# A change to a kernel

A Trainium2 kernel in raw Bass. Each change is traced through the code before it is run; then its result is given, and at the end why.

## The inputs

From the reference program:

~~~python
kernel_name = 'mk_adaln_ffn_d1_seqx_r4_7a4c13'
~~~

The reference program's inputs, by name, type and shape:

~~~text
x: float32 [32, 256, 256]
fside_BxSxS_0: float32 [32, 256, 256]
itok_B_0_5: int32 [32]
L0_cond_braak_embed: float32 [6, 256]
L0_ffn_norm_w: float32 [256]
L0_ffn_w1: float32 [1024, 256]
L0_ffn_w3: float32 [1024, 256]
L0_ffn_w2: float32 [256, 1024]
L0_ffn_gate_w: float32 [8, 256]
L0_ffn_a1: float32 [8, 16, 256]
L0_ffn_b1: float32 [8, 1024, 16]
L0_ffn_a3: float32 [8, 16, 256]
L0_ffn_b3: float32 [8, 1024, 16]
L0_ffn_a2: float32 [8, 16, 1024]
L0_ffn_b2: float32 [8, 256, 16]
~~~

## The kernel

This version passes the check below. Parts that the changes do not touch are left out, as marked.

~~~python
from contextlib import ExitStack
import concourse.bass as bass
from concourse import mybir
from concourse.alu_op_type import AluOpType as ALU
F32 = mybir.dt.float32
F32R = mybir.dt.float32r
BF16 = mybir.dt.bfloat16
I32 = mybir.dt.int32
ACT = mybir.ActivationFunctionType
AXIS = mybir.AxisListType
P = 128
BATCH, S, D = 32, 256, 256
F, E, R = 1024, 8, 16
STAGES = 6
ER = E * R
SC = S // P
DC = D // P
FC = F // P
TILE = 512
KT = TILE // P
TILES = BATCH * S // TILE
COLS = BATCH * SC
SCALING = 32.0 / 16.0
EPS = 1e-06
RING = 4
GROUP = 4
GCOLS = GROUP * SC
RSQRT_SEED = float(0x5F3759DF)
def adaln_moe_ffn(nc, x, side, itok, embed, norm_w, w1, w3, w2, gate_w, a1, b1, a3, b3, a2, b2, out):
    ctx = ExitStack()
    with ctx:
        def sem(name):
            return ctx.enter_context(nc.semaphore(name))
        def sems(name, n):
            return [sem(f"{name}{k}") for k in range(n)]
        def sb(stack, name, shape, dt=F32):
            return stack.enter_context(nc.sbuf_tensor(name, shape, dt))
        bank = [ctx.enter_context(nc.psum_tensor(f"bank{k}", [P, 512], F32)) for k in range(8)]
        t_scratch = nc.dram_tensor("t_scratch", [BATCH * P, DC * S], F32, kind="Internal").ap()
        hot_scratch = nc.dram_tensor("hot_scratch", [2, E, COLS, P], BF16, kind="Internal").ap()
        scale_scratch = nc.dram_tensor("scale_scratch", [2, COLS, P], F32, kind="Internal").ap()
        ident = sb(ctx, "ident", [P, P])
# ... lines 43 to 45 left out
        def split(name, shape, stack=ctx):
            return sb(stack, name + "_hi", shape, F32R), sb(stack, name + "_lo", shape, F32R)
        w1T = split("w1T", [P, DC, F])
        w3T = split("w3T", [P, DC, F])
        w2T = split("w2T", [P, FC, D])
# ... lines 51 to 54 left out
        b2T = split("b2T", [ER, D])
# ... lines 56 to 73 left out
        hot_rows = sb(ctx, "hot_rows", [2 * GCOLS * E, P], BF16)
        scale_rows = sb(ctx, "scale_rows", [2 * GCOLS, P])
        gate_in = sb(ctx, "gate_in", [E, D])
        nw = sb(ctx, "nw", [P, DC])
        bias = sb(ctx, "bias", [P, SC, BATCH])
        neg_max = [sb(ctx, f"neg_max{k}", [P, SC]) for k in range(2)]
        early = ExitStack()
        w1_in = sb(early, "w1_in", [P, FC, D])
        w3_in = sb(early, "w3_in", [P, FC, D])
        w2_in = sb(early, "w2_in", [P, DC, F])
        b1_in = sb(early, "b1_in", [P, E, FC * R])
        b3_in = sb(early, "b3_in", [P, E, FC * R])
        b1_by_j = sb(early, "b1_by_j", [P, FC, E, R])
# ... lines 87 to 107 left out
        late = ctx
# ... lines 109 to 125 left out
        s_hi = [sb(late, f"s_hi{k}", [P, TILE], F32R) for k in range(2)]
        s_lo = [sb(late, f"s_lo{k}", [P, TILE], F32R) for k in range(2)]
        br_hi = [sb(late, f"br_hi{k}", [P, TILE], F32R) for k in range(2)]
        br_lo = [sb(late, f"br_lo{k}", [P, TILE], F32R) for k in range(2)]
        z_a = sb(late, "z_a", [ER, TILE])
        z_b = sb(late, "z_b", [ER, TILE])
        z_hi = sb(late, "z_hi", [ER, TILE], F32R)
        z_lo = sb(late, "z_lo", [ER, TILE], F32R)
        yT = sb(late, "yT", [P, DC, TILE])
        y_scaled = sb(late, "y_scaled", [P, KT // 2, D])
        rt = [sb(late, f"rt{k}", [P, KT]) for k in range(2)]
        x_out = [sb(late, f"x_out{k}", [P, KT, D]) for k in range(2)]
        const_ready = sem("const_ready")
        stage_loaded = sem("stage_loaded")
        gate_loaded = sem("gate_loaded")
        a13_loaded = sem("a13_loaded")
        w1_loaded = sem("w1_loaded")
# ... lines 143 to 202 left out
        act_b_ready = sem("act_b_ready")
# ... lines 204 to 208 left out
        down_done = sem("down_done")
        z_in_ready = sem("z_in_ready")
        z_a_ready = sem("z_a_ready")
        z_b_ready = sem("z_b_ready")
        z_ready = sem("z_ready")
        z_hi_ready = sem("z_hi_ready")
        z_lo_ready = sem("z_lo_ready")
        y_ready = sem("y_ready")
        y0_copied = sem("y0_copied")
        y1_copied = sem("y1_copied")
        yT_ready = sem("yT_ready")
        y_scaled_ready = sem("y_scaled_ready")
        out_a_ready = sem("out_a_ready")
        out_b_ready = sem("out_b_ready")
        block = ctx.enter_context(nc.Block())
        def f32(ap):
            return ap.bitcast(F32)
        jobs = []
        def nw_at(c):
            return nw[:, c:c + 1]
# ... lines 229 to 233 left out
        for src, dst in ((w1_in, w1T), (w3_in, w3T)):
# ... lines 235 to 239 left out
        B_JOB = len(jobs)
        for src, dst in ((b1_by_j, b1T), (b3_by_j, b3T)):
# ... lines 242 to 259 left out
        JOBS = len(jobs)
        JOBS_PER_STEP = 2
        JOB_STEPS = range(JOBS // JOBS_PER_STEP)
        B_STEPS = range(2, 4)
        A13_JOB, W1_JOB, W3_JOB = 0, 1, 5
        B_LOADS, STAGE_LOADS, GATE_LOADS, A13_LOADS, B2_LOADS = 2, 2, 2, 2, 2
        ROUTE_STEP = JOB_STEPS[-1] + 1
        TILE_LOADS = 16 * 5
        def jobs_of(c):
            return range(JOBS_PER_STEP * c, JOBS_PER_STEP * (c + 1))
        qT_bank, kT_bank, score_bank, probT_bank, o_bank, gate_bank, row_bank, bias_bank = bank
        w_bank = bank[6:8]
        GATE_STRIDE = 16
        ROWS_STEP = ROUTE_STEP + 10
        TILE_STEPS = range(ROWS_STEP + 1, ROWS_STEP + 7)
        T0_STEPS = range(28, 30)
        def group_in(c):
            return c // 2 + 1
        ROUTE_TILES = range(0, TILES - 2, 2)
        def chunk_no(c, j=0):
            return FC * c + j
        h1_bank, h3_bank = (bank[0], bank[2]), (bank[1], bank[3])
        y_bank, sa_bank, ba_bank = (bank[4], bank[5]), bank[6], bank[7]
# ... lines 283 to 296 left out
            def store(c):
                sp.wait_ge(oT_copied, c + 1)
                sp.dma_start(t_scratch[bass.ds(P * c, P), :], oT[c % 2][:, :]
                             ).then_inc(t_stored[c % 2], 16)
            def store_rows(r):
                sp.wait_ge(rows_copied, r + 1)
                cols = bass.ds(GCOLS * r, GCOLS)
                sp.dma_start(hot_scratch[:, :, cols].rearrange("w e c n -> (w e) c n"), hot_rows[:, :]
                             ).then_inc(rows_stored, 16)
                sp.dma_start(scale_scratch[:, cols], scale_rows[:, :]).then_inc(rows_stored, 16)
            def step(c):
                load(c + 3)
                store(c - 1)
# ... lines 310 to 329 left out
            def load_t(c):
                par = c % 2
                sp.dma_start(t_in[par][:, :, :, :].rearrange("p b c s -> p b (c s)"),
                             t_seqs[bass.ds(2 * c, 2)].rearrange("b p n -> p b n")
                             ).then_inc(tile_loaded[par], 16)
            def load_masks(c):
                par, cols = c % 2, bass.ds(KT * c, KT)
                for w, dst in enumerate((mask1, mask_d)):
                    rows = hot_scratch[w, :, cols].rearrange("e k n -> e (k n)").unsqueeze(1)
                    sp.dma_start(dst[par][:, :], rows.to_broadcast([E, R, TILE])).then_inc(tile_loaded[par], 16)
            def load_scales(c):
                par, cols = c % 2, bass.ds(KT * c, KT)
                for w, dst in enumerate((rho, rstd)):
                    row = scale_scratch[w, cols].rearrange("k n -> (k n)")
                    sp.dma_start(dst[par][:, :], row.partition_broadcast(P)).then_inc(tile_loaded[par], 16)
            def load_tile(c):
                sp.wait_ge(z_lo_ready, c - 1)
                load_t(c)
                sp.wait_ge(rows_stored, 32 * (c // 2 + 1))
                load_masks(c)
                load_scales(c)
# ... lines 351 to 369 left out
            def load_x(c):
                sp.dma_start(x_out[c % 2][:, :, :],
                             x_rows[bass.ds(KT * c, KT)].rearrange("k p d -> p k d")
                             ).then_inc(x_loaded[c % 2], 16)
            def store_out(c):
                half = KT // 2
                for ready, k in ((out_a_ready, 0), (out_b_ready, half)):
                    sp.wait_ge(ready, c + 1)
                    sp.dma_start(out_rows[bass.ds(KT * c + k, half)].rearrange("k p d -> p k d"),
                                 x_out[c % 2][:, k:k + half, :]).then_inc(out_stored[c % 2], 16)
            def stored(c):
                sp.wait_ge(out_stored[c % 2], 32 * (c // 2 + 1))
# ... lines 382 to 393 left out
            def tile(c, routes=False):
                load_tile(c + 1)
                store_out(c - 1)
                stored(c - 1)
                load_x(c + 1)
                if routes:
                    store_rows(group_in(c))
# ... lines 401 to 408 left out
        def _(pool):
# ... lines 410 to 418 left out
            def value_low(c):
                pool.wait_ge(value_hi_ready, c + 1)
                hi, lo = value[c % 2]
                nc.gpsimd.tensor_tensor(lo[:, :, :], kv[c % RING][:, :, :], f32(hi[:, :, :]), ALU.subtract
                                        ).then_inc(value_lo_ready, 1)
            def sum_squares(c):
                pool.wait_ge(oT_squared, c + 1)
                nc.gpsimd.tensor_tensor(sq_sum[c % 2][:, :], oT_sq[c % 2][:, 0:S], oT_sq[c % 2][:, S:2 * S], ALU.add
                                        ).then_inc(sq_summed, 1)
            def step(c):
                value_low(c)
                if c >= 1:
                    sum_squares(c - 1)
            def t_low(c):
                pool.wait_ge(t_hi_ready, c + 1)
                nc.gpsimd.tensor_tensor(t_lo[c % 2][:, :, :], t_scaled[:, :, :], f32(t_hi[c % 2][:, :, :]),
                                        ALU.subtract).then_inc(t_lo_ready, 1)
# ... lines 436 to 445 left out
            def v_low(c, k):
                pool.wait_ge(v_hi_ready, 4 * c + k + 1)
                nc.gpsimd.tensor_tensor(v_lo[k][:, :], v_full[k][:, :], f32(v_hi[k][:, :]),
                                        ALU.subtract).then_inc(v_lo_ready, 1)
            def add_residual(c):
                half = x_out[c % 2][:, KT // 2:KT, :]
                pool.wait_ge(y_scaled_ready, c + 1)
                pool.wait_ge(x_loaded[c % 2], 16 * (c // 2 + 1))
                nc.gpsimd.tensor_tensor(half, y_scaled[:, :, :], half, ALU.add).then_inc(out_b_ready, 1)
            v_low(0, 0)
            v_low(0, 1)
# ... lines 457 to 460 left out
            def tile(c):
                for k in range(4):
                    v_low(c, k)
                add_residual(c - 1)
                t_low(c + 1)
            for c in range(1, TILES - 1):
                tile(c)
            for k in range(4):
                v_low(TILES - 1, k)
            add_residual(TILES - 2)
            add_residual(TILES - 1)
        @block.scalar
        def _(act):
            def weight_high(n):
                act.wait_ge(wT_ready, n + 1)
                for col, cols, hi, lo, scale in jobs[n][1]:
                    last = nc.scalar.activation(hi, w_bank[n % 2][:, col:col + cols], ACT.Copy, scale=scale)
                last.then_inc(w_hi_ready, 1)
            def qk_high(c):
                act.wait_ge(qkT_ready, c + 1)
                nc.scalar.activation(qT[c % 2][0][:, :], qT_bank[:, :], ACT.Copy).then_inc(qT_hi_ready, 1)
                nc.scalar.activation(kT[c % 2][0][:, :], kT_bank[:, :], ACT.Copy).then_inc(kT_hi_ready, 1)
            def value_high(c):
                act.wait_ge(seq_loaded[c % RING], 32 * (c // RING + 1))
                nc.scalar.activation(value[c % 2][0][:, :, :], kv[c % RING][:, :, :], ACT.Copy
                                     ).then_inc(value_hi_ready, 1)
            def exp(c):
                act.wait_ge(max_ready, c + 1)
                for h in range(SC):
                    last = nc.scalar.activation(prob[c % 2][:, h, :], score_bank[:, h * S:(h + 1) * S], ACT.Exp,
                                                bias=neg_max[c % 2][:, h:h + 1],
                                                accum_out=row_sum[c % RING][:, h:h + 1])
                last.then_inc(prob_ready, 1)
            def probT_high(c):
                act.wait_ge(probT_ready, c + 1)
                nc.scalar.activation(probT[c % 2][0][:, :], probT_bank[:, :], ACT.Copy).then_inc(probT_hi_ready, 1)
            def copy_oT(c):
                act.wait_ge(o_ready, c + 1)
                if c >= 2:
                    act.wait_ge(t_stored[c % 2], 16 * (c // 2))
                nc.scalar.activation(oT[c % 2][:, :], o_bank[:, :], ACT.Copy).then_inc(oT_copied, 1)
                nc.scalar.activation(oT_sq[c % 2][:, :], o_bank[:, :], ACT.Square).then_inc(oT_squared, 1)
            def exp_gap(r):
                act.wait_ge(gap_ready, r + 1)
                nc.scalar.activation(scales[:, 0, :], g_t[:, :], ACT.Exp).then_inc(rho_ready, 1)
            def copy_rows(r, src, first=False):
                act.wait_ge(rows_ready, r + 1)
                if not first:
                    act.wait_ge(rows_stored, 32 * r)
                nc.scalar.activation(hot_rows[:, :], src[:, 0:P], ACT.Copy)
                nc.scalar.activation(scale_rows[:, :], src[0:2 * GCOLS, P:2 * P], ACT.Copy).then_inc(rows_copied, 1)
            def step(c, jobs_here=False):
# ... lines 513 to 524 left out
                if jobs_here and c > 0:
                    weight_high(jobs_of(c)[1])
            act.dma_start(itok_in[:, :], itok.partition_broadcast(STAGES)).then_inc(stage_loaded, 16)
            act.dma_start(embed_in[:, :], embed).then_inc(stage_loaded, 16)
            qk_high(0)
            act.wait_ge(gate_wT_ready, 1)
            for c in range(DC):
                last = nc.scalar.activation(gateT[:, c, :], row_bank[:, c * E:(c + 1) * E], ACT.Copy,
# ... lines 533 to 538 left out
            def t_high(c):
                act.wait_ge(t_scaled_ready, c + 1)
                nc.scalar.activation(t_hi[c % 2][:, :, :], t_scaled[:, :, :], ACT.Copy).then_inc(t_hi_ready, 1)
            def v_high(c, k):
                act.wait_ge(v_ready, 4 * c + k + 1)
                nc.scalar.activation(v_hi[k][:, :], v_full[k][:, :], ACT.Copy).then_inc(v_hi_ready, 1)
            def first_silu(c, j):
                act.wait_ge(h1_first, chunk_no(c, j) + 1)
                nc.scalar.activation(silu_a[j % 2][:, :], h1_bank[j % 2][:, :], ACT.Silu).then_inc(silu_a_ready, 1)
            def second_silu(c, j):
                act.wait_ge(h1_second, chunk_no(c, j) + 1)
                nc.scalar.activation(silu_b[:, :], h1_bank[j % 2][:, :], ACT.Silu).then_inc(silu_b_ready, 1)
            def down_high(c, j, buffer_used=True):
                n = chunk_no(c, j)
                if buffer_used:
                    act.wait_ge(down_done, n - 1)
                act.wait_ge(act_s_ready, n + 1)
                nc.scalar.activation(s_hi[j % 2][:, :], act_s[j % 2][:, :], ACT.Copy).then_inc(s_hi_ready, 1)
                act.wait_ge(act_br_ready, n + 1)
                nc.scalar.activation(br_hi[j % 2][:, :], act_br[j % 2][:, :], ACT.Copy).then_inc(br_hi_ready, 1)
            def z_high(c):
                act.wait_ge(z_ready, c + 1)
                nc.scalar.activation(z_hi[:, :], z_a[:, :], ACT.Copy).then_inc(z_hi_ready, 1)
            def copy_y0(c):
                act.wait_ge(y_ready, c + 1)
                nc.scalar.activation(yT[:, 0, :], y_bank[0][:, :], ACT.Copy).then_inc(y0_copied, 1)
            def scale_y(c):
                act.wait_ge(yT_ready, 2 * c + 1)
                act.wait_ge(rt_ready, c + 1)
                for k in range(KT // 2, KT):
                    last = nc.scalar.activation(y_scaled[:, k - KT // 2, :], h3_bank[0][:, (k % 2) * D:(k % 2 + 1) * D],
                                                ACT.Copy, scale=rt[c % 2][:, k:k + 1])
                last.then_inc(y_scaled_ready, 1)
            def act_tile(c, first=False, last=False, routes=False):
                v_high(c, 0)
                v_high(c, 1)
                if first:
                    copy_oT(BATCH - 1)
                else:
                    second_silu(c - 1, FC - 1)
                    act.wait_ge(h3_second, chunk_no(c))
                v_high(c, 2)
                v_high(c, 3)
                if not first:
                    down_high(c - 1, FC - 1)
                first_silu(c, 0)
                for j in range(1, FC):
                    first_silu(c, j)
                    if j == 1 and not first:
                        z_high(c - 1)
                    if j == 2 and not first:
                        copy_y0(c - 1)
                    second_silu(c, j - 1)
                    if j == 3 and not first:
                        scale_y(c - 1)
                    if j == 7 and routes:
                        copy_rows(group_in(c), h1_bank[0])
                    down_high(c, j - 1, buffer_used=not (first and j < 3))
                    if j == 4 and routes:
                        exp_gap(group_in(c))
                    if j == 6 and not last:
                        t_high(c + 1)
            copy_rows(0, row_bank, first=True)
            for c in range(ROWS_STEP, BATCH):
                step(c)
                if c == T0_STEPS[-1]:
                    t_high(0)
            end = TILES - 1
            for c in range(TILES):
                act_tile(c, first=c == 0, last=c == end, routes=c in ROUTE_TILES)
            second_silu(end, FC - 1)
            down_high(end, FC - 1)
            z_high(end)
            copy_y0(end)
            act.wait_ge(out_b_ready, end)
            scale_y(end)
        @block.vector
        def _(dve):
            dve.wait_ge(stage_loaded, 16 * STAGE_LOADS)
            dve.wait_ge(const_ready, 5)
            nc.vector.tensor_copy(itok_f[:, :], itok_in[:, :]).then_inc(stage_ready, 1)
            dve.wait_ge(stage_ready, 1)
# ... lines 621 to 626 left out
            def weight_low(n):
                dve.wait_ge(w_hi_ready, n + 1)
                for col, cols, hi, lo, scale in jobs[n][1]:
                    last = nc.vector.scalar_tensor_tensor(lo, w_bank[n % 2][:, col:col + cols], scale, f32(hi),
                                                          ALU.mult, ALU.subtract)
                last.then_inc(w_lo_ready, 1)
            def add_bias(c, buffer_used=True):
                if buffer_used:
                    dve.wait_ge(qkT_ready, c - 1)
# ... lines 636 to 640 left out
            def qk_low(c):
                dve.wait_ge(qT_hi_ready, c + 1)
                nc.vector.tensor_tensor(qT[c % 2][1][:, :], qT_bank[:, :], f32(qT[c % 2][0][:, :]), ALU.subtract)
                dve.wait_ge(kT_hi_ready, c + 1)
                nc.vector.tensor_tensor(kT[c % 2][1][:, :], kT_bank[:, :], f32(kT[c % 2][0][:, :]), ALU.subtract
                                        ).then_inc(qkT_lo_ready, 1)
            def row_max(c):
                dve.wait_ge(scores_ready, c + 1)
                nc.vector.tensor_reduce(neg_max[c % 2][:, :], score_bank[:, :].rearrange("p (h t) -> p h t", h=SC),
                                        AXIS.X, ALU.max, negate=True).then_inc(max_ready, 1)
            def probT_low(c):
                dve.wait_ge(probT_hi_ready, c + 1)
                nc.vector.tensor_tensor(probT[c % 2][1][:, :], probT_bank[:, :], f32(probT[c % 2][0][:, :]),
                                        ALU.subtract).then_inc(probT_lo_ready, 1)
# ... lines 655 to 666 left out
            ROUTE_OPS = 30
            def link(r, k, ins):
                ins.then_inc(route_chain, 1)
                dve.wait_ge(route_chain, ROUTE_OPS * r + k)
            def bcast(ap):
                return ap.unsqueeze(2).to_broadcast([P, GCOLS, E])
            rank = rank_key[:, :].unsqueeze(1).to_broadcast([P, GCOLS, E])
            def pick_best(r, k, best):
                link(r, k, nc.vector.tensor_reduce(best[:, :], g_logits[:, :, :], AXIS.X, ALU.max))
                link(r, k + 1, nc.vector.tensor_tensor(g_key[:, :, :], g_logits[:, :, :], bcast(best[:, :]), ALU.is_equal))
            def pick_hot(r, k, hot):
                link(r, k, nc.vector.tensor_tensor(g_key[:, :, :], g_key[:, :, :], rank, ALU.mult))
                link(r, k + 1, nc.vector.tensor_reduce(g_best[:, :], g_key[:, :, :], AXIS.X, ALU.max))
                link(r, k + 2, nc.vector.tensor_tensor(hot[:, :, :], g_key[:, :, :], bcast(g_best[:, :]), ALU.is_equal))
            def route_copy(r):
                cols = bass.ds(GCOLS * r, GCOLS)
                dve.wait_ge(gate_read, GROUP * r + GROUP)
                link(r, 1, nc.vector.tensor_scalar(g_logits[:, :, :], logits[:, cols, :], 1.0, None, ALU.mult))
                link(r, 2, nc.vector.tensor_scalar(g_z[:, :], mean_sq[:, cols], 1.0, None, ALU.mult))
                pick_best(r, 3, g_top1)
            def route_hot1(r):
                pick_hot(r, 5, g_hot1)
            def route_rest(r):
                link(r, 8, nc.vector.scalar_tensor_tensor(g_logits[:, :, :], g_hot1[:, :, :], -3.0e38,
                                                          g_logits[:, :, :], ALU.mult, ALU.add))
                pick_best(r, 9, g_top2)
            def route_hot2(r):
                pick_hot(r, 11, g_hot2)
            def route_hots(r, first=False):
                if not first:
                    dve.wait_ge(rows_ready, r)
                link(r, 14, nc.vector.tensor_copy(hots[:, 0].rearrange("p e c -> p c e"), g_hot1[:, :, :]))
                link(r, 15, nc.vector.tensor_tensor(hots[:, 1].rearrange("p e c -> p c e"), g_hot2[:, :, :], g_hot1[:, :, :], ALU.subtract))
            def route_first(r):
                route_copy(r)
                route_hot1(r)
            def route_second(r):
                route_rest(r)
                route_hot2(r)
                route_hots(r)
            def newton(r, n):
                target = scales[:, 1] if n == 2 else g_y[:, :]
                link(r, 18 + 3 * n, nc.vector.tensor_tensor(g_t[:, :], g_y[:, :], g_y[:, :], ALU.mult))
                link(r, 19 + 3 * n, nc.vector.scalar_tensor_tensor(g_t[:, :], g_t[:, :], -0.5, g_z[:, :],
                                                                   ALU.mult, ALU.mult))
                link(r, 20 + 3 * n, nc.vector.scalar_tensor_tensor(target, g_t[:, :], 1.5, g_y[:, :],
                                                                   ALU.add, ALU.mult))
            def rsqrt_seed(r):
                y_bits, z_bits = g_y[:, :].bitcast(I32), g_z[:, :].bitcast(I32)
                link(r, 16, nc.vector.tensor_scalar(y_bits, z_bits, 1, None, ALU.logical_shift_right))
                link(r, 17, nc.vector.tensor_scalar(y_bits, y_bits, -1.0, RSQRT_SEED, ALU.mult, ALU.add))
            def route_rstd(r):
                rsqrt_seed(r)
                for n in range(3):
                    newton(r, n)
            def route_gap(r):
                link(r, 27, nc.vector.tensor_tensor(g_t[:, :], g_top2[:, :], g_top1[:, :], ALU.subtract))
                nc.vector.tensor_tensor(g_t[:, :], g_t[:, :], scales[:, 1], ALU.mult).then_inc(gap_ready, 1)
            def route_weight(r):
                dve.wait_ge(rho_ready, r + 1)
                link(r, 28, nc.vector.tensor_scalar(g_y[:, :], scales[:, 0], 1.0, None, ALU.add))
                link(r, 29, nc.vector.reciprocal(g_y[:, :], g_y[:, :]))
                link(r, 30, nc.vector.tensor_scalar(w_first[:, bass.ds(GCOLS * r, GCOLS)], g_y[:, :], 1.0, None, ALU.mult))
            def scale_t(c, dc):
                ins = nc.vector.tensor_tensor(t_scaled[:, dc, :].rearrange("p (b s) -> p b s", b=2),
                                              t_in[c % 2][:, :, dc, :],
                                              rstd[c % 2][:, :].rearrange("p (b s) -> p b s", b=2), ALU.mult)
                if dc == DC - 1:
                    ins.then_inc(t_scaled_ready, 1)
            def wait_tile(c, buffer_used=True):
                dve.wait_ge(tile_loaded[c % 2], TILE_LOADS * (c // 2 + 1))
                if buffer_used:
                    dve.wait_ge(t_lo_ready, c)
            def load_weight(c, buffer_used=True):
                if buffer_used:
                    dve.wait_ge(out_a_ready, c - 1)
                    dve.wait_ge(y_scaled_ready, c - 1)
                nc.vector.tensor_scalar(rt[c % 2][:, :], w_first[:, bass.ds(KT * c, KT)], 1.0, None,
                                        ALU.mult).then_inc(rt_ready, 1)
# ... lines 746 to 791 left out
            qk_low(0)
            def mask_u(c, first=False):
                dve.wait_ge(u_ready, c + 1)
                if first:
                    dve.wait_ge(value_lo_ready, BATCH)
                else:
                    dve.wait_ge(v_lo_ready, 4 * c)
                for k in range(4):
                    u = (h1_bank[0], h3_bank[0])[k % 2]
                    m = (mask1, mask_d)[k // 2][c % 2]
                    nc.vector.tensor_tensor(v_full[k][:, :], u[:, :], m[:, :], ALU.mult).then_inc(v_ready, 1)
            def first_act(c, j):
                dve.wait_ge(h3_first, chunk_no(c, j) + 1)
                dve.wait_ge(silu_a_ready, chunk_no(c, j) + 1)
                nc.vector.tensor_tensor(act_a[j % 2][:, :], silu_a[j % 2][:, :], h3_bank[j % 2][:, :], ALU.mult
                                        ).then_inc(act_a_ready, 1)
            def second_act(c, j):
                n = chunk_no(c, j)
                dve.wait_ge(h3_second, n + 1)
                dve.wait_ge(silu_b_ready, n + 1)
                nc.vector.tensor_tensor(act_b[:, :], silu_b[:, :], h3_bank[j % 2][:, :], ALU.mult
                                        ).then_inc(act_b_ready, 1)
                dve.wait_ge(act_b_ready, n + 1)
                nc.vector.tensor_tensor(act_br[j % 2][:, :], act_b[:, :], rho[c % 2][:, :], ALU.mult
                                        ).then_inc(act_br_ready, 1)
                dve.wait_ge(act_br_ready, n + 1)
                dve.wait_ge(act_a_ready, n + 1)
                nc.vector.tensor_tensor(act_s[j % 2][:, :], act_a[j % 2][:, :], act_br[j % 2][:, :], ALU.add
                                        ).then_inc(act_s_ready, 1)
            def down_low(c, j):
                n = chunk_no(c, j)
                dve.wait_ge(s_hi_ready, n + 1)
                nc.vector.tensor_tensor(s_lo[j % 2][:, :], act_s[j % 2][:, :], f32(s_hi[j % 2][:, :]), ALU.subtract)
                dve.wait_ge(br_hi_ready, n + 1)
                nc.vector.tensor_tensor(br_lo[j % 2][:, :], act_br[j % 2][:, :], f32(br_hi[j % 2][:, :]), ALU.subtract
                                        ).then_inc(down_in_ready, 1)
            def mask_z(c):
                n = c + 1
                dve.wait_ge(z_in_ready, n)
                nc.vector.tensor_tensor(z_b[:, :], ba_bank[:, :], mask_d[c % 2][:, :], ALU.mult).then_inc(z_b_ready, 1)
                nc.vector.tensor_tensor(z_a[:, :], sa_bank[:, :], mask1[c % 2][:, :], ALU.mult).then_inc(z_a_ready, 1)
                dve.wait_ge(z_b_ready, n)
                dve.wait_ge(z_a_ready, n)
                nc.vector.tensor_tensor(z_a[:, :], z_a[:, :], z_b[:, :], ALU.add).then_inc(z_ready, 1)
                dve.wait_ge(z_hi_ready, n)
                nc.vector.tensor_tensor(z_lo[:, :], z_a[:, :], f32(z_hi[:, :]), ALU.subtract).then_inc(z_lo_ready, 1)
            def copy_y1(c):
                dve.wait_ge(y_ready, c + 1)
                nc.vector.tensor_copy(yT[:, 1, :], y_bank[1][:, :]).then_inc(y1_copied, 1)
            def add_residual(c):
                dve.wait_ge(yT_ready, 2 * c + 2)
                dve.wait_ge(x_loaded[c % 2], 16 * (c // 2 + 1))
                for k in range(KT // 2):
                    last = nc.vector.scalar_tensor_tensor(x_out[c % 2][:, k, :], h1_bank[0][:, k * D:(k + 1) * D],
                                                          rt[c % 2][:, k:k + 1], x_out[c % 2][:, k, :],
                                                          ALU.mult, ALU.add)
                last.then_inc(out_a_ready, 1)
            def dve_tile(c, first=False, last=False, routes=False):
                mask_u(c, first)
                if first:
                    keep_gate(BATCH - 2)
                    keep_gate(BATCH - 1)
                else:
                    second_act(c - 1, FC - 1)
                    down_low(c - 1, FC - 1)
                first_act(c, 0)
                for j in range(1, FC):
                    first_act(c, j)
                    if j == 1 and not first:
                        mask_z(c - 1)
                    if j == 2 and not first:
                        copy_y1(c - 1)
                    second_act(c, j - 1)
                    if j == 3 and not first:
                        add_residual(c - 1)
                    if j == 5 and not last:
                        wait_tile(c + 1)
                        scale_t(c + 1, 0)
                        scale_t(c + 1, 1)
                        load_weight(c + 1, buffer_used=not first)
                    down_low(c, j - 1)
                    if j == 2 and routes:
                        route_first(group_in(c))
                    if j == 3 and routes:
                        route_second(group_in(c))
                    if j == 4 and routes:
                        route_rstd(group_in(c))
                        route_gap(group_in(c))
                    if j == 6 and routes:
                        route_weight(group_in(c))
                    if j == 4 and first:
                        for k in range(2):
                            dve.wait_ge(t_stored[k], 16 * BATCH // 2)
            for c in range(BATCH):
                step(c, c in JOB_STEPS)
            end = TILES - 1
            for c in range(TILES):
                dve_tile(c, first=c == 0, last=c == end, routes=c in ROUTE_TILES)
            second_act(end, FC - 1)
            down_low(end, FC - 1)
            mask_z(end)
            copy_y1(end)
            add_residual(end)
        @block.tensor
        def _(pe):
            def product(dst, w, x_parts, start, stop, grouped=True):
                (w_hi, w_lo), (x_hi, x_lo) = w, x_parts
                nc.tensor.matmul(dst, w_hi, x_hi, start=start, stop=False, skip_group_check=not grouped)
                nc.tensor.matmul(dst, w_hi, x_lo, start=False, stop=False, skip_group_check=not grouped)
                return nc.tensor.matmul(dst, w_lo, x_hi, start=False, stop=stop, skip_group_check=not grouped)
            def at(parts, *index):
                return parts[0][index], parts[1][index]
            ALL = slice(None)
# ... lines 905 to 933 left out
            def transpose_seq(src, dst):
                for dc in range(DC):
                    for h in range(SC):
                        last = nc.tensor.transpose(dst[:, dc * S + h * P:dc * S + (h + 1) * P],
                                                   src[:, h, dc * P:(dc + 1) * P], ident[:, :])
                return last
            def transpose_qk(c):
                pe.wait_ge(q_ready, c + 1)
                transpose_seq(q[c % 2], qT_bank)
                transpose_seq(kv[c % RING], kT_bank).then_inc(qkT_ready, 1)
            def first_transpose_qk():
                pe.wait_ge(seq_loaded[0], 32)
                transpose_seq(kv[0], kT_bank)
                pe.wait_ge(q_ready, 1)
                transpose_seq(q[0], qT_bank).then_inc(qkT_ready, 1)
# ... lines 949 to 956 left out
            def transpose_prob(c):
                pe.wait_ge(prob_ready, c + 1)
                for tc in range(SC):
                    for h in range(SC):
                        last = nc.tensor.transpose(probT_bank[:, tc * S + h * P:tc * S + (h + 1) * P],
                                                   prob[c % 2][:, h, tc * P:(tc + 1) * P], ident[:, :])
                last.then_inc(probT_ready, 1)
# ... lines 964 to 972 left out
            def gate(c, first=False):
                if first:
                    pe.wait_ge(gate_w_copied, 1)
                else:
                    pe.wait_ge(gate_read, c)
                pe.wait_ge(oT_copied, c + 1)
                for h in range(SC):
                    for dc in range(DC):
                        nc.tensor.matmul(gate_bank[:, h * GATE_STRIDE:h * GATE_STRIDE + E],
                                         oT[c % 2][:, dc * S + h * P:dc * S + (h + 1) * P],
                                         gateT[:, dc, :], start=(dc == 0), stop=(dc == DC - 1))
                pe.wait_ge(sq_summed, c + 1)
                for h in range(SC):
                    col = h * GATE_STRIDE + E
                    last = nc.tensor.matmul(gate_bank[:, col:col + 1], sq_sum[c % 2][:, h * P:(h + 1) * P],
                                            ones[:, :], start=True, stop=True)
                last.then_inc(gate_ready, 1)
            def transpose_rows(r, dst):
                pe.wait_ge(rho_ready, r + 1)
                nc.tensor.transpose(dst[:, 0:P], hots[:, :, :, :].rearrange("p w e c -> p (w e c)"), ident[:, :])
                nc.tensor.transpose(dst[0:2 * GCOLS, P:2 * P], scales[:, :, :].rearrange("p w c -> p (w c)"),
                                    ident[:, :]).then_inc(rows_ready, 1)
# ... lines 995 to 1028 left out
            def first_expert(c, j):
                f = slice(j * P, (j + 1) * P)
                for wT, bT, dst, k, done in ((w1T, b1T, h1_bank[j % 2], 0, h1_first),
                                             (w3T, b3T, h3_bank[j % 2], 1, h3_first)):
                    for dc in range(DC):
                        product(dst[:, :], at(wT, ALL, dc, f), (t_hi[c % 2][:, dc], t_lo[c % 2][:, dc]), dc == 0, False)
                    if j == 0:
                        pe.wait_ge(v_lo_ready, 4 * c + k + 1)
                    product(dst[:, :], at(bT, ALL, f), (v_hi[k][:, :], v_lo[k][:, :]), False, True).then_inc(done, 1)
            def second_expert(c, j):
                if j == 0:
                    pe.wait_ge(v_lo_ready, 4 * c + 4)
                pe.wait_ge(act_a_ready, chunk_no(c, j) + 1)
                f = slice(j * P, (j + 1) * P)
                for bT, dst, k, done in ((b1T, h1_bank[j % 2], 2, h1_second), (b3T, h3_bank[j % 2], 3, h3_second)):
                    product(dst[:, :], at(bT, ALL, f), (v_hi[k][:, :], v_lo[k][:, :]), False, True, grouped=False
                            ).then_inc(done, 1)
            def down_y(c, j):
                pe.wait_ge(down_in_ready, chunk_no(c, j) + 1)
                for half in range(DC):
                    last = product(y_bank[half][:, :], at(w2T, ALL, j, slice(half * P, (half + 1) * P)),
                                   (s_hi[j % 2][:, :], s_lo[j % 2][:, :]), j == 0, False)
                return last
            def down_z(c, j):
                pe.wait_ge(down_in_ready, chunk_no(c, j) + 1)
                product(sa_bank[:, :], at(a2T, ALL, j), (s_hi[j % 2][:, :], s_lo[j % 2][:, :]), j == 0, j == FC - 1)
                return product(ba_bank[:, :], at(a2T, ALL, j), (br_hi[j % 2][:, :], br_lo[j % 2][:, :]),
                               j == 0, j == FC - 1)
            def finish_y(c):
                pe.wait_ge(z_lo_ready, c + 1)
                for half in range(DC):
                    last = product(y_bank[half][:, :], at(b2T, ALL, slice(half * P, (half + 1) * P)),
                                   (z_hi[:, :], z_lo[:, :]), False, True)
                last.then_inc(y_ready, 1)
            def transpose_y(c):
                for dst, ks in ((h3_bank[0], (2, 3)), (h1_bank[0], (0, 1))):
                    for k in ks:
                        for half in range(DC):
                            col = (k % 2) * D + half * P
                            last = nc.tensor.transpose(dst[:, col:col + P], yT[:, half, k * P:(k + 1) * P], ident[:, :])
                    last.then_inc(yT_ready, 1)
            def wait_y_copied(c):
                pe.wait_ge(y0_copied, c + 1)
                pe.wait_ge(y1_copied, c + 1)
            def pe_tile(c, first=False, routes=False, routed=False):
                n = chunk_no(c)
                if not first:
                    pe.wait_ge(act_b_ready, n - 1)
                if routed:
                    pe.wait_ge(rows_copied, group_in(c) + 1)
                low_rank(c)
                if first:
                    gate(BATCH - 2)
                    attend(BATCH - 1)
                else:
                    second_expert(c - 1, FC - 1)
                    down_y(c - 1, FC - 2)
                    down_z(c - 1, FC - 2).then_inc(down_done, 1)
                pe.wait_ge(v_ready, 4 * c + 4)
                first_expert(c, 0)
                if first:
                    gate(BATCH - 1)
                for j in range(1, FC):
                    if j == 4 and not first:
                        pe.wait_ge(out_a_ready, c)
                        pe.wait_ge(y_scaled_ready, c)
                    elif not (first and j == 1):
                        pe.wait_ge(act_b_ready, n + j - 1)
                    first_expert(c, j)
                    if j == 1 and not first:
                        down_z(c - 1, FC - 1).then_inc(z_in_ready, 1)
                    if j == 2 and not first:
                        finish_y(c - 1)
                    second_expert(c, j - 1)
                    if j == 1 and not first:
                        down_y(c - 1, FC - 1).then_inc(down_done, 1)
                    if j == 2:
                        if first:
                            pe.wait_ge(gate_read, BATCH)
                            pe.wait_ge(rows_copied, 1)
                        down_z(c, 0)
                        if not first:
                            wait_y_copied(c - 1)
                        down_y(c, 0).then_inc(down_done, 1)
                    elif j == 3:
                        down_y(c, 1)
                        if not first:
                            pe.wait_ge(act_b_ready, n + 3)
                            transpose_y(c - 1)
                        down_z(c, 1).then_inc(down_done, 1)
                    elif j >= 4:
                        down_y(c, j - 2)
                        if j == 7 and routes:
                            pe.wait_ge(act_b_ready, n + 7)
                            transpose_rows(group_in(c), h1_bank[0])
                        down_z(c, j - 2).then_inc(down_done, 1)
            end = TILES - 1
            for c in range(TILES):
                pe_tile(c, first=c == 0, routes=c in ROUTE_TILES, routed=c - 1 in ROUTE_TILES)
            second_expert(end, FC - 1)
            down_y(end, FC - 2)
            down_z(end, FC - 2).then_inc(down_done, 1)
            down_z(end, FC - 1).then_inc(z_in_ready, 1)
            down_y(end, FC - 1).then_inc(down_done, 1)
            finish_y(end)
            pe.wait_ge(act_b_ready, chunk_no(end, FC))
            wait_y_copied(end)
            transpose_y(end)
_INS = ['x', 'fside_BxSxS_0', 'itok_B_0_5', 'L0_cond_braak_embed', 'L0_ffn_norm_w', 'L0_ffn_w1', 'L0_ffn_w3',
        'L0_ffn_w2', 'L0_ffn_gate_w', 'L0_ffn_a1', 'L0_ffn_b1', 'L0_ffn_a3', 'L0_ffn_b3', 'L0_ffn_a2', 'L0_ffn_b2']
def kernel(**inputs):
    import numpy as np
    import concourse.bacc as bacc
    from concourse.bass_utils import run_bass_kernel_spmd
    nc = bacc.Bacc("TRN2", target_bir_lowering=False, num_devices=1)
    arrays, args = {}, []
    for name in _INS:
        a = np.ascontiguousarray(inputs[name])
        arrays[f"in_{name}"] = a
        args.append(nc.dram_tensor(f"in_{name}", a.shape, mybir.dt.from_np(a.dtype), kind="ExternalInput").ap())
    args.append(nc.dram_tensor("out_0", (BATCH, S, D), F32, kind="ExternalOutput").ap())
    adaln_moe_ffn(nc, *args)
    r = run_bass_kernel_spmd(nc, [arrays], core_ids=[0])
    return r.results[0]["out_0"]
~~~

## The check

Each version is built for the chip and then run in the instruction-level simulator with its race detector on. The run must end, and the outputs must be finite and agree with the reference within bounds. A version can fail by a data race, a semaphore race, a deadlock, NaN or inf, wrong values, a read of memory that it has not written, or a refusal by the build. The simulator fills memory that was never written with NaN and refuses most reads of bytes that still belong to an earlier tile. The race detector takes semaphore waits and drains, with what follows from them, as order. Queue order serves between TensorE's matmuls and transposes, except in the row-tile case below; on another engine it does not order a compute instruction's write after an earlier compute instruction's read, whatever the distance. It also counts as data races, when nothing orders them, two engines on one PSUM bank and 32-partition quadrant, reads included; two matmuls from different row tiles of one tiling mode into one bank and quadrant; and two Pool instructions in which different Q7 cores both read or both write the same 16 partitions, the cores being counted from each operand's start partition. A wait on an engine's compute instruction covers its earlier compute instructions. Most reads of SBUF or PSUM bytes last written under another tensor's name are refused, padding included.

## Change 1, to the kernel above

~~~diff
--- before.py
+++ after.py
@@ -77,6 +77,7 @@
         nw = sb(ctx, "nw", [P, DC])
         bias = sb(ctx, "bias", [P, SC, BATCH])
         neg_max = [sb(ctx, f"neg_max{k}", [P, SC]) for k in range(2)]
+        rt = [sb(ctx, f"rt{k}", [P, KT]) for k in range(2)]
         early = ExitStack()
         w1_in = sb(early, "w1_in", [P, FC, D])
         w3_in = sb(early, "w3_in", [P, FC, D])
@@ -131,9 +132,7 @@
         z_b = sb(late, "z_b", [ER, TILE])
         z_hi = sb(late, "z_hi", [ER, TILE], F32R)
         z_lo = sb(late, "z_lo", [ER, TILE], F32R)
-        yT = sb(late, "yT", [P, DC, TILE])
         y_scaled = sb(late, "y_scaled", [P, KT // 2, D])
-        rt = [sb(late, f"rt{k}", [P, KT]) for k in range(2)]
         x_out = [sb(late, f"x_out{k}", [P, KT, D]) for k in range(2)]
         const_ready = sem("const_ready")
         stage_loaded = sem("stage_loaded")
@@ -214,9 +213,6 @@
         z_hi_ready = sem("z_hi_ready")
         z_lo_ready = sem("z_lo_ready")
         y_ready = sem("y_ready")
-        y0_copied = sem("y0_copied")
-        y1_copied = sem("y1_copied")
-        yT_ready = sem("yT_ready")
         y_scaled_ready = sem("y_scaled_ready")
         out_a_ready = sem("out_a_ready")
         out_b_ready = sem("out_b_ready")
@@ -468,7 +464,6 @@
             for k in range(4):
                 v_low(TILES - 1, k)
             add_residual(TILES - 2)
-            add_residual(TILES - 1)
         @block.scalar
         def _(act):
             def weight_high(n):
@@ -559,14 +554,11 @@
             def z_high(c):
                 act.wait_ge(z_ready, c + 1)
                 nc.scalar.activation(z_hi[:, :], z_a[:, :], ACT.Copy).then_inc(z_hi_ready, 1)
-            def copy_y0(c):
-                act.wait_ge(y_ready, c + 1)
-                nc.scalar.activation(yT[:, 0, :], y_bank[0][:, :], ACT.Copy).then_inc(y0_copied, 1)
             def scale_y(c):
-                act.wait_ge(yT_ready, 2 * c + 1)
+                act.wait_ge(y_ready, 2 * c + 2)
                 act.wait_ge(rt_ready, c + 1)
                 for k in range(KT // 2, KT):
-                    last = nc.scalar.activation(y_scaled[:, k - KT // 2, :], h3_bank[0][:, (k % 2) * D:(k % 2 + 1) * D],
+                    last = nc.scalar.activation(y_scaled[:, k - KT // 2, :], y_bank[1][:, (k % 2) * D:(k % 2 + 1) * D],
                                                 ACT.Copy, scale=rt[c % 2][:, k:k + 1])
                 last.then_inc(y_scaled_ready, 1)
             def act_tile(c, first=False, last=False, routes=False):
@@ -584,16 +576,14 @@
                 first_silu(c, 0)
                 for j in range(1, FC):
                     first_silu(c, j)
-                    if j == 1 and not first:
-                        z_high(c - 1)
                     if j == 2 and not first:
-                        copy_y0(c - 1)
+                        scale_y(c - 1)
                     second_silu(c, j - 1)
-                    if j == 3 and not first:
-                        scale_y(c - 1)
                     if j == 7 and routes:
                         copy_rows(group_in(c), h1_bank[0])
                     down_high(c, j - 1, buffer_used=not (first and j < 3))
+                    if j == 1 and not first:
+                        z_high(c - 1)
                     if j == 4 and routes:
                         exp_gap(group_in(c))
                     if j == 6 and not last:
@@ -609,9 +599,6 @@
             second_silu(end, FC - 1)
             down_high(end, FC - 1)
             z_high(end)
-            copy_y0(end)
-            act.wait_ge(out_b_ready, end)
-            scale_y(end)
         @block.vector
         def _(dve):
             dve.wait_ge(stage_loaded, 16 * STAGE_LOADS)
@@ -825,9 +812,12 @@
                 dve.wait_ge(br_hi_ready, n + 1)
                 nc.vector.tensor_tensor(br_lo[j % 2][:, :], act_br[j % 2][:, :], f32(br_hi[j % 2][:, :]), ALU.subtract
                                         ).then_inc(down_in_ready, 1)
-            def mask_z(c):
+            def mask_z(c, last=False):
                 n = c + 1
-                dve.wait_ge(z_in_ready, n)
+                if last:
+                    dve.wait_ge(z_in_ready, 1)
+                else:
+                    dve.wait_ge(down_done, chunk_no(c, FC))
                 nc.vector.tensor_tensor(z_b[:, :], ba_bank[:, :], mask_d[c % 2][:, :], ALU.mult).then_inc(z_b_ready, 1)
                 nc.vector.tensor_tensor(z_a[:, :], sa_bank[:, :], mask1[c % 2][:, :], ALU.mult).then_inc(z_a_ready, 1)
                 dve.wait_ge(z_b_ready, n)
@@ -835,17 +825,15 @@
                 nc.vector.tensor_tensor(z_a[:, :], z_a[:, :], z_b[:, :], ALU.add).then_inc(z_ready, 1)
                 dve.wait_ge(z_hi_ready, n)
                 nc.vector.tensor_tensor(z_lo[:, :], z_a[:, :], f32(z_hi[:, :]), ALU.subtract).then_inc(z_lo_ready, 1)
-            def copy_y1(c):
-                dve.wait_ge(y_ready, c + 1)
-                nc.vector.tensor_copy(yT[:, 1, :], y_bank[1][:, :]).then_inc(y1_copied, 1)
-            def add_residual(c):
-                dve.wait_ge(yT_ready, 2 * c + 2)
+            def add_residual(c, half, ready):
+                dve.wait_ge(y_ready, 2 * c + half + 1)
                 dve.wait_ge(x_loaded[c % 2], 16 * (c // 2 + 1))
-                for k in range(KT // 2):
-                    last = nc.vector.scalar_tensor_tensor(x_out[c % 2][:, k, :], h1_bank[0][:, k * D:(k + 1) * D],
+                for h in range(KT // 2):
+                    k = half * KT // 2 + h
+                    last = nc.vector.scalar_tensor_tensor(x_out[c % 2][:, k, :], y_bank[half][:, h * D:(h + 1) * D],
                                                           rt[c % 2][:, k:k + 1], x_out[c % 2][:, k, :],
                                                           ALU.mult, ALU.add)
-                last.then_inc(out_a_ready, 1)
+                last.then_inc(ready, 1)
             def dve_tile(c, first=False, last=False, routes=False):
                 mask_u(c, first)
                 if first:
@@ -857,13 +845,11 @@
                 first_act(c, 0)
                 for j in range(1, FC):
                     first_act(c, j)
+                    if j == 2 and not first:
+                        add_residual(c - 1, 0, out_a_ready)
+                    second_act(c, j - 1)
                     if j == 1 and not first:
                         mask_z(c - 1)
-                    if j == 2 and not first:
-                        copy_y1(c - 1)
-                    second_act(c, j - 1)
-                    if j == 3 and not first:
-                        add_residual(c - 1)
                     if j == 5 and not last:
                         wait_tile(c + 1)
                         scale_t(c + 1, 0)
@@ -889,9 +875,10 @@
                 dve_tile(c, first=c == 0, last=c == end, routes=c in ROUTE_TILES)
             second_act(end, FC - 1)
             down_low(end, FC - 1)
-            mask_z(end)
-            copy_y1(end)
-            add_residual(end)
+            mask_z(end, last=True)
+            add_residual(end, 0, out_a_ready)
+            dve.wait_ge(out_b_ready, end)
+            add_residual(end, 1, out_b_ready)
         @block.tensor
         def _(pe):
             def product(dst, w, x_parts, start, stop, grouped=True):
@@ -1043,11 +1030,13 @@
                 for bT, dst, k, done in ((b1T, h1_bank[j % 2], 2, h1_second), (b3T, h3_bank[j % 2], 3, h3_second)):
                     product(dst[:, :], at(bT, ALL, f), (v_hi[k][:, :], v_lo[k][:, :]), False, True, grouped=False
                             ).then_inc(done, 1)
+            def y_block(k):
+                return y_bank[k // 2][:, k % 2 * D:(k % 2 + 1) * D]
             def down_y(c, j):
                 pe.wait_ge(down_in_ready, chunk_no(c, j) + 1)
-                for half in range(DC):
-                    last = product(y_bank[half][:, :], at(w2T, ALL, j, slice(half * P, (half + 1) * P)),
-                                   (s_hi[j % 2][:, :], s_lo[j % 2][:, :]), j == 0, False)
+                for k in range(KT):
+                    last = product(y_block(k), at((s_hi[j % 2], s_lo[j % 2]), ALL, slice(k * P, (k + 1) * P)),
+                                   at(w2T, ALL, j), j == 0 and k % 2 == 0, False, grouped=False)
                 return last
             def down_z(c, j):
                 pe.wait_ge(down_in_ready, chunk_no(c, j) + 1)
@@ -1056,20 +1045,14 @@
                                j == 0, j == FC - 1)
             def finish_y(c):
                 pe.wait_ge(z_lo_ready, c + 1)
-                for half in range(DC):
-                    last = product(y_bank[half][:, :], at(b2T, ALL, slice(half * P, (half + 1) * P)),
-                                   (z_hi[:, :], z_lo[:, :]), False, True)
-                last.then_inc(y_ready, 1)
-            def transpose_y(c):
-                for dst, ks in ((h3_bank[0], (2, 3)), (h1_bank[0], (0, 1))):
-                    for k in ks:
-                        for half in range(DC):
-                            col = (k % 2) * D + half * P
-                            last = nc.tensor.transpose(dst[:, col:col + P], yT[:, half, k * P:(k + 1) * P], ident[:, :])
-                    last.then_inc(yT_ready, 1)
-            def wait_y_copied(c):
-                pe.wait_ge(y0_copied, c + 1)
-                pe.wait_ge(y1_copied, c + 1)
+                for k in range(KT):
+                    last = product(y_block(k), at((z_hi, z_lo), ALL, slice(k * P, (k + 1) * P)),
+                                   at(b2T, ALL, ALL), False, True, grouped=False)
+                    if k % 2 == 1:
+                        last.then_inc(y_ready, 1)
+            def wait_y_read(c):
+                pe.wait_ge(out_a_ready, c + 1)
+                pe.wait_ge(y_scaled_ready, c + 1)
             def pe_tile(c, first=False, routes=False, routed=False):
                 n = chunk_no(c)
                 if not first:
@@ -1089,32 +1072,25 @@
                 if first:
                     gate(BATCH - 1)
                 for j in range(1, FC):
-                    if j == 4 and not first:
-                        pe.wait_ge(out_a_ready, c)
-                        pe.wait_ge(y_scaled_ready, c)
-                    elif not (first and j == 1):
+                    if not (first and j == 1):
                         pe.wait_ge(act_b_ready, n + j - 1)
                     first_expert(c, j)
-                    if j == 1 and not first:
-                        down_z(c - 1, FC - 1).then_inc(z_in_ready, 1)
                     if j == 2 and not first:
                         finish_y(c - 1)
                     second_expert(c, j - 1)
                     if j == 1 and not first:
-                        down_y(c - 1, FC - 1).then_inc(down_done, 1)
+                        down_y(c - 1, FC - 1)
+                        down_z(c - 1, FC - 1).then_inc(down_done, 1)
                     if j == 2:
                         if first:
                             pe.wait_ge(gate_read, BATCH)
                             pe.wait_ge(rows_copied, 1)
                         down_z(c, 0)
                         if not first:
-                            wait_y_copied(c - 1)
+                            wait_y_read(c - 1)
                         down_y(c, 0).then_inc(down_done, 1)
                     elif j == 3:
                         down_y(c, 1)
-                        if not first:
-                            pe.wait_ge(act_b_ready, n + 3)
-                            transpose_y(c - 1)
                         down_z(c, 1).then_inc(down_done, 1)
                     elif j >= 4:
                         down_y(c, j - 2)
@@ -1131,9 +1107,6 @@
             down_z(end, FC - 1).then_inc(z_in_ready, 1)
             down_y(end, FC - 1).then_inc(down_done, 1)
             finish_y(end)
-            pe.wait_ge(act_b_ready, chunk_no(end, FC))
-            wait_y_copied(end)
-            transpose_y(end)
 _INS = ['x', 'fside_BxSxS_0', 'itok_B_0_5', 'L0_cond_braak_embed', 'L0_ffn_norm_w', 'L0_ffn_w1', 'L0_ffn_w3',
         'L0_ffn_w2', 'L0_ffn_gate_w', 'L0_ffn_a1', 'L0_ffn_b1', 'L0_ffn_a3', 'L0_ffn_b3', 'L0_ffn_a2', 'L0_ffn_b2']
 def kernel(**inputs):
~~~

### Trace

1. Hunks in order.
 - `rt` (two [128,4] F32, 16 bytes per partition each) moves ahead of `early`; `yT` (4096 bytes) goes, so `y_scaled` and `x_out` move down.
 - `y0_copied`, `y1_copied`, `yT_ready` go.
 - Pool drops `add_residual(TILES - 1)`.
 - ACT drops `copy_y0`; `scale_y` waits `y_ready >= 2c+2`, reads `y_bank[1]` (bank 5) and moves to j=2; `z_high` moves behind `down_high` at j=1; the tail loses `scale_y(end)`.
 - DVE: `mask_z` waits `down_done` (last: `z_in_ready`) and moves behind `second_act`; `copy_y1` goes; `add_residual` takes a half, reads bank 4 or 5, moves to j=2; the tail does both halves, the second incrementing `out_b_ready`.
 - PE: `down_y`/`finish_y` make token-major y in `y_block(k)`; `transpose_y` goes; `wait_y_read` appears; the j=4 wait becomes `act_b_ready`; chunk 7 does `down_y` then `down_z`.

2. Shapes and legality. Stationary is `s_hi[j%2][:, 128k:128k+128]`, [128 f, 128 tokens]; moving is `w2T[:, j, :]`, [128 f, 256]. The Trainium skill's tensor-engine page gives `lhsT.T @ rhs`, so the output is [128 tokens, 256], and `y_block(k)` has 256 F32 columns, half a bank. `finish_y`: `z_hi[:, 128k:...]` against `b2T[:, :]`, [128, 256]. All four operand families are F32R. The three split terms keep hi·hi, hi·lo, lo·hi. `half * KT // 2 + h` gives k = 0,1 or 2,3, matching `y_block` and `x_out[:, k, :]`. The transpose was needed only for the former feature-major y, so no layout step is missing.

3. Does the shared bank lose a partial sum? `start` is `j == 0 and k % 2 == 0`. Bank 4: k=0 starts, three matmuls fill columns 0–255; k=1 has no start and writes columns 256–511. The PSUM skill page says `first_mm` clears the whole bank's bits and a later matmul without it overwrites where the bit is clear, with columns tracked separately. So k=1's first matmul overwrites stale data and the next two add. For j=1..7 and `finish_y` there is no start. Bank 5 behaves alike with k=2,3. `grouped=False` sets `skip_group_check` on all of them. Numbers come out whole.

4. `down_done` count. Per tile: j=2 (+1), j=3 (+1), j=4..7 (+4), next tile's head (+1), next tile's j=1 (+1): 8. `mask_z(c-1)` waits 8c, which is exactly the increment on `down_z(c-1, 7)`; for c=1 that is 8. For c=15 the tail has `z_in_ready` incremented once, and `dve.wait_ge(z_in_ready, 1)` matches. `down_high` for chunk n waits n-1; each increment still follows both `down_y` and `down_z` of its chunk, except the final one, which comes after both too. Operand buffers are safe.

5. Deadlock at tile c, j=1? PE waits `act_b_ready >= 8c` (`second_act(c-1,7)`, DVE's head), runs `first_expert(c,1)`, `second_expert(c,0)`, then `down_y`, `down_z(c-1,7)`, needing `down_in_ready >= 8c` from DVE's head. DVE: `first_act(c,1)`, `second_act(c,0)`, `mask_z(c-1)`. ACT: `second_silu(c,0)`, `down_high(c,0)` (needs `down_done >= 8c-1`, given at PE's head, and `act_s_ready` from `second_act(c,0)`), then `z_high(c-1)`. DVE's `z_hi_ready` wait is met by that, and `down_low(c,0)` follows. Nothing waits backward.

6. At j=2: PE `first_expert(c,2)`, `finish_y(c-1)` on `z_lo_ready >= c`; `y_ready` reaches 2c-1 then 2c. DVE does `first_act(c,2)`, then `add_residual(c-1,0,...)`; ACT does `first_silu(c,2)`, then `scale_y(c-1)`. PE meanwhile does `second_expert(c,1)`, `down_z(c,0)` (`down_in_ready >= 8c+1`, from DVE's j=1), then `wait_y_read(c-1)`, satisfied by the two reads. The chain runs forward. At j=3 `down_high(c,2)` needs `down_done >= 8c+1`, given after `down_y(c,0)`.

7. Bank conflicts. `add_residual` half 0 starts at `y_ready` 2c-1, when bank 4 is complete and PE is in bank 5. `scale_y` reads bank 5 after both. PE re-enters banks 4 and 5 only in `down_y(c,0)`, behind `out_a_ready >= c` and `y_scaled_ready >= c`. `mask_z` reads banks 6 and 7; PE's next write there is `down_z(c,0)`, behind `finish_y`'s `z_lo_ready`. In the tail PE is in banks 4 and 5 while DVE reads 6 and 7. No overlap appears.

8. The changed j=4 wait: `first_expert(c,4)` overwrites banks 0 and 2, last read by `second_silu(c,2)` and `second_act(c,2)`. `act_b_ready >= n+3` is that `second_act`, itself behind `silu_b_ready`. It also orders rewrites of `silu_a[0]` and `silu_b`.

9. Write-after-read left by removed waits.
 - `y_scaled`: does `scale_y(c-1)` overrun Pool's `add_residual(c-2)`? Pool issues that before `v_low(c,*)`; PE waits `v_lo_ready >= 4c+4` in `second_expert(c,0)` before `finish_y(c-1)`, and ACT waits `y_ready >= 2c`. A wait on an engine's compute instruction covers its earlier compute instructions, so it is ordered.
 - `z_hi`: ACT saw `y_ready >= 2c` in `scale_y(c-1)` before `z_high(c)`.
 - `z_lo`: DVE saw only 2c-1, while k=2,3 may still read it. The next writer, `mask_z(c)`, waits a later PE increment, which covers them; in the tail `z_in_ready` does.
 - `z_a`, read by DVE's `z_lo` subtraction: `z_lo_ready`, PE, then that same PE increment order the rewrite.
 - `rt`: `load_weight(c+1)` waits both `out_a_ready` and `y_scaled_ready >= c`, covering both readers of tile c-1. DVE's reads follow its write through `down_in_ready`, PE and `y_ready`.
 - Masks: `load_tile(c+1)` waits `z_lo_ready >= c`, after `mask_z(c-1)`.

10. Two engines on `out_b_ready`. Pool increments 15 times (tiles 0–14); DVE increments once, after `dve.wait_ge(out_b_ready, end)` with end=15. The 16th cannot come before the 15th, so SP's waits each have one meaning. DVE's half 1 waits `y_ready >= 32` (2×16) and `x_loaded`; nothing else writes `x_out[1][:, 2:4]` there. Nothing in the printed lines waits for `y_scaled_ready` 16.

11. Layout. Late tensors shrink by about 4 KiB and the early part grows 32 bytes before padding; the total cannot be formed. `rt` no longer shares bytes with `early`. `y_scaled` is first written in tile 1, long after DVE's `t_stored` waits. The first `load_x` calls for the shifted `x_out` are in omitted lines, so their order against earlier users of those bytes cannot be read here.

12. Weighing: counts, banks and reuse all close. The riskiest new access is k=1's matmul without start in a bank that k=0 cleared, closed by `j == 0 and k % 2 == 0` together with `wait_y_read`. The residual doubt is the shifted `x_out`. The forecast is a pass.

Verdict before the run: it passes the check (chance of passing: 86 in 100).

### Result

The version passed the check. It also gave the right result on a Trainium2 chip.

## Why change 1 passed

A near version failed with a semaphore race:

~~~text
SemaphoreRace: DVE (I-6184) increments semaphore 188:out_b_ready from 15 to 16 and is not ordered after SP (I-448)'s wait for it >= 15, which can be met by Pool (I-801) (incremented it to 15) and also by this update: on hardware the wait may pass after either.
~~~

From that version to this one:

~~~diff
--- before.py
+++ after.py
@@ -878,4 +878,5 @@
             mask_z(end, last=True)
             add_residual(end, 0, out_a_ready)
+            dve.wait_ge(out_b_ready, end)
             add_residual(end, 1, out_b_ready)
         @block.tensor
~~~

The easiest place to break is `out_b_ready`, which now has two incrementing engines. Pool's `add_residual` increments it for tiles 0 to 14, reaching 15. DVE's `add_residual(end, 1, out_b_ready)` supplies the 16th. SP's `store_out(c)` does `sp.wait_ge(ready, c + 1)`, so its wait for 15 must mean that Pool has finished the second half of tile 14.

Without a further wait, `add_residual(end, 1, out_b_ready)` waits only for `y_ready` and `x_loaded`, behind the earlier waits of DVE's own queue, such as `z_in_ready` and `z_hi_ready` in `mask_z`. None of these waits for Pool's last increment. The near version's message says this: DVE (I-6184) goes from 15 to 16 and is not ordered after SP (I-448)'s wait for at least 15, which Pool (I-801) or this update can meet. The wait could then pass with Pool's residual for tile 14 unfinished. I-801 is likely `add_residual(TILES - 2)`.

The one differing line, `dve.wait_ge(out_b_ready, end)` with end = 15, makes DVE's increment follow Pool's fifteenth. Fourteen Pool increments plus DVE's can no longer make 15. The rule, that a wait must not be satisfiable by different unordered increments, comes from the message and the stated check. This version passed, and gave the right result on a chip.

The trace in hindsight. The forecast was right. Step 10 decided it: Pool's 15 increments, DVE's one, and the wait for 15 between them match the near version's message.

Step 8 is false in "overwrites banks 0 and 2": `h1_bank` is banks 0 and 2, `h3_bank` banks 1 and 3, so chunk 4 writes `h1_bank[0]` and `h3_bank[0]`, banks 0 and 1. The named readers and the wait for n+3 are right for those banks, so the step still closes.

Step 11 rested on left-out lines for the first loads into the shifted `x_out`; the pass settles that doubt, as far as the simulator and this chip run show. The step 4 count of 8 and the `y_ready` values in steps 6 and 10 recount correctly.

To carry over. When a change gives a counting semaphore a second incrementing engine, check, for each wait that does not count the new increment, that this increment is ordered after the wait or after the increments that the wait counts, so that each earlier threshold can be met by only the intended increments.
